# A change to a kernel

A Trainium2 kernel in raw Bass. Each change is traced through the code before it is run; then its result is given, and at the end why.

## The inputs

From the reference program:

~~~python
kernel_name = 'mk_cond_seq_d4_seqx_r2_7553a3'
~~~

The reference program's inputs, by name, type and shape:

~~~text
x: float32 [8, 512, 512]
cond_256: float32 [8, 128]
L0_cond_norm_w: float32 [512, 128]
L0_cond_up_w: float32 [4096, 512]
L0_cond_down_w: float32 [512, 2048]
L1_cond_Wd: float32 [128, 512]
L1_cond_bd: float32 [128]
L1_cond_Wu: float32 [512, 128]
L1_cond_bu: float32 [512]
L1_cond_Wdd: float32 [65536, 128]
L1_cond_bdd: float32 [65536]
L1_cond_Wdu: float32 [65536, 128]
L1_cond_bdu: float32 [65536]
L2_cond_weight: float32 [512]
L2_cond_bias: float32 [512]
L2_cond_lin_w: float32 [512, 128]
L2_cond_lin_b: float32 [512]
L3_cond_attn_gamma_w: float32 [512, 128]
L3_cond_attn_beta_w: float32 [512, 128]
L3_cond_W_q: float32 [512, 512]
L3_cond_W_k: float32 [512, 512]
L3_cond_W_v: float32 [512, 512]
L3_cond_W_o: float32 [512, 512]
L3_cond_attn_alpha_w: float32 [512, 128]
L3_cond_ffn_gamma_w: float32 [512, 128]
L3_cond_ffn_beta_w: float32 [512, 128]
L3_cond_gate_w: float32 [2048, 512]
L3_cond_hidden_w: float32 [2048, 512]
L3_cond_out_w: float32 [512, 2048]
L3_cond_out_b: float32 [512]
L3_cond_ffn_alpha_w: float32 [512, 128]
~~~

## The kernel

This version passes the check below. Parts that the changes do not touch are left out, as marked.

~~~python
from contextlib import ExitStack
import concourse.bass as bass
from concourse import mybir
F32 = mybir.dt.float32
F16 = mybir.dt.float16
BF16 = mybir.dt.bfloat16
ALU = mybir.AluOpType
ACT = mybir.ActivationFunctionType
AX = mybir.AxisListType
P = 128
NB, S, D = 8, 512, 512
C = D // P
FF = 2048
NJ = FF // P
NH, DH = 16, 32
BN = 128
PIECE = 2048
UP_PIECES = 8
# ... lines 19 to 63 left out
def layer0(nc, t, dram):
    with ExitStack() as ctx:
        def sb(name, shape, dt=F32):
            return ctx.enter_context(nc.sbuf_tensor(name, shape, dt))
        def sem(name):
            return ctx.enter_context(nc.semaphore(name))
        up_hi = sb("up_hi", [P, NJ, C, 2 * P], F16)
        up_lo = sb("up_lo", [P, NJ, C, 2 * P], F16)
# ... lines 72 to 77 left out
        h0_hi = sb("h0_hi", [P, C, S], F16)
        h0_lo = sb("h0_lo", [P, C, S], F16)
# ... lines 80 to 89 left out
        hyw_hi = sb("hyw_hi", [P, 2, HALF], F16)
        hyw_lo = sb("hyw_lo", [P, 2, HALF], F16)
        hy_out = sb("hy_out", [P, 2, NB, HY_HALF])
        cond = sb("cond", [P, NB])
        cond_hl = sb("cond_hl", [P, 2 * NB], F16)
        cond_h0 = sb("cond_h0", [P, 2 * NB], F16)
# ... lines 96 to 100 left out
        ps_u = ctx.enter_context(nc.psum_tensor("ps_u", [P, 4, S], F32))
        ps_hy = ctx.enter_context(nc.psum_tensor("ps_hy", [P, 2, S], F32))
        ps_d = ctx.enter_context(nc.psum_tensor("ps_d", [P, S], F32))
        ps_sq = ctx.enter_context(nc.psum_tensor("ps_sq", [P, S], F32))
# ... lines 105 to 160 left out
        with nc.Block() as block:
            @block.sync
            def _(sp):
# ... lines 164 to 166 left out
                for dst, src in ((t["ident"][:], "ident"), (t["pvec"][:], "pvec"), (t["bd"][:], "bd"),
                                 (t["base"][:], "base_w"), (base_b, "base_b")):
                    sp.dma_start(dst, dram[src]).then_inc(const_in, 16)
# ... lines 170 to 243 left out
            def _(pe):
# ... lines 245 to 254 left out
                def hyper(p, k):
# ... lines 256 to 258 left out
                    for m in range(HY_CHUNK):
# ... lines 260 to 263 left out
                        mm = nc.tensor.matmul(out, hyw_lo[:, k % 2, w], cond_h0[:], start=False, stop=True)
                    mm.then_inc(hy_mm, 1)
                def spread(p):
# ... lines 267 to 269 left out
                    for bank, col in ((ps_d, inv_col), (ps_sq, max_col)):
                        for k in range(4):
                            mm = nc.tensor.matmul(bank[:, k * P:(k + 1) * P],
                                                  col[:, k:k + 1].broadcast_to((P, P)), t["ident"][:],
                                                  start=True, stop=True)
                    mm.then_inc(max_spread, 1)
                def down(p, c):
# ... lines 277 to 282 left out
                    for j in range(NJ):
                        mm = nc.tensor.matmul(ps_d[:], down_q[:, j, c * P:(c + 1) * P], q[:, j, :],
                                              start=(j == 0), stop=(j == NJ - 1))
                    mm.then_inc(down_done, 1)
                def turn(b):
                    pe.wait_ge(max_step, MAX_STEPS * b + MAX_STEPS)
                    for k in range(4):
                        mm = nc.tensor.transpose(ps_sq[:, k * P:(k + 1) * P], run_max[:, k * P:(k + 1) * P],
                                                 t["ident"][:])
                    mm.then_inc(max_turned, 1)
                def batch(b, last):
                    first = isinstance(b, int) and b == 0
                    for j in range(NJ):
# ... lines 296 to 301 left out
                        for part in range(2):
                            bank = ps_u[:, 2 * (j % 2) + part, :]
                            for c in range(C):
# ... lines 305 to 310 left out
                                mm = nc.tensor.matmul(bank, lo, h0_hi[:, c, :], start=False, stop=(c == C - 1))
                        mm.then_inc(up_done, 1)
# ... lines 313 to 346 left out
                for j in range(NJ):
                    if j % 4 == 0:
                        pe.wait_ge(q_ready, 4 * (NB - 1) + j // 4 + 1)
                    for c in range(C):
                        mm = nc.tensor.matmul(ps_u[:, c, :], down_q[:, j, c * P:(c + 1) * P], q[:, j, :],
                                              start=(j == 0), stop=(j == NJ - 1))
                        if j == NJ - 1:
                            mm.then_inc(down_done, 1)
            @block.scalar
            def _(act):
# ... lines 357 to 365 left out
                def high_parts(n):
                    if not (isinstance(n, int) and n == 0):
                        act.wait_ge(up_done, NJ * n)
                    for c in range(C):
                        act.wait_ge(hf_done, C * n + (c + 1))
                        nc.scalar.activation(h0_hi[:, c, :], x_next[:, c, :], ACT.Copy).then_inc(hi_done, 1)
# ... lines 372 to 377 left out
                def piece(n):
                    act.wait_ge(ring_in[n % RING], 16 * (n // RING + 1))
                    nc.scalar.activation(up_hi[:, n, :, :].rearrange("p c f -> p (c f)"),
                                         ring[:, n % RING, :], ACT.Copy, scale=UP_SCALE).then_inc(piece_act, 1)
                def hyper_high(p, k):
# ... lines 383 to 385 left out
                    nc.scalar.activation(hyw_hi[:, k % 2, :], ring[:, k % RING, :], ACT.Copy, scale=HW_SCALE)\
# ... lines 387 to 392 left out
                def keep_max(p):
# ... lines 394 to 396 left out
                    nc.scalar.activation(y_max[:], ps_sq[:], ACT.Copy).then_inc(y_max_ready, 1)
                act.wait_ge(consts_set, 5)
                act.wait_ge(condw_in, 32)
                nc.scalar.activation(cond_hl[:, 0:NB], cond[:], ACT.Copy, scale=HC_SCALE).then_inc(cond_split, 1)
                nc.scalar.activation(cond_h0[:, 0:NB], cond[:], ACT.Copy, scale=HC_SCALE).then_inc(cond_split, 1)
                squares(0)
                act.wait_ge(cond_done, 1)
                nc.scalar.activation(t["cn"][:].rearrange("p i c b -> p (i c b)"), ps_hy[:, 0, 0:8 * C * NB],
                                     ACT.Copy).then_inc(cond_out, 1)
# ... lines 406 to 450 left out
            def _(dve):
                def add_squares(n):
# ... lines 453 to 462 left out
                    dve.sem_inc(sumsq_ready, 1)
# ... lines 464 to 472 left out
                def low_parts(n):
                    for c in range(C):
                        dve.wait_ge(hi_done, C * n + (c + 1))
                        nc.vector.tensor_tensor(h0_lo[:, c, :], x_next[:, c, :], h0_hi[:, c, :], ALU.subtract)\
                            .then_inc(h0_ready, 1)
                def piece(n):
                    dve.wait_ge(piece_act, n + 1)
                    nc.vector.scalar_tensor_tensor(out=up_lo[:, n, :, :].rearrange("p c f -> p (c f)"),
                                                   in0=ring[:, n % RING, :], scalar=UP_SCALE,
                                                   in1=up_hi[:, n, :, :].rearrange("p c f -> p (c f)"),
                                                   op0=ALU.mult, op1=ALU.subtract).then_inc(piece_dve, 1)
# ... lines 484 to 503 left out
                def hyper_low(p, k):
                    dve.wait_ge(hyw_hi_done, HY_CHUNKS * p + (k + 1))
                    nc.vector.scalar_tensor_tensor(out=hyw_lo[:, k % 2, :], in0=ring[:, k % RING, :],
                                                   scalar=HW_SCALE, in1=hyw_hi[:, k % 2, :],
                                                   op0=ALU.mult, op1=ALU.subtract).then_inc(hyw_done, 1)
# ... lines 509 to 535 left out
                def quantise(p, g):
# ... lines 537 to 545 left out
                    nc.vector.tensor_scalar(q[:, 4 * g:4 * g + 4, :], part, ROUND, ROUND,
                                            ALU.add, ALU.subtract).then_inc(q_ready, 1)
                def y_chunk(p, c, src):
# ... lines 549 to 554 left out
                    nc.vector.scalar_tensor_tensor(out=y_tmp[:], in0=src, scalar=w_mean127[:],
# ... lines 556 to 559 left out
                nc.vector.scalar_tensor_tensor(out=cond_hl[:, NB:2 * NB], in0=cond[:], scalar=HC_SCALE,
                                               in1=cond_hl[:, 0:NB], op0=ALU.mult, op1=ALU.subtract)\
# ... lines 562 to 647 left out
                    y_chunk(NB - 1, c, ps_u[:, c, :])
def layers123(nc, t, dram):
    with ExitStack() as ctx:
        def sb(name, shape, dt=F32):
            return ctx.enter_context(nc.sbuf_tensor(name, shape, dt))
        def sem(name):
            return ctx.enter_context(nc.semaphore(name))
        w_hi = sb("w_hi", [P, 4, C, D], F16)
        w_lo = sb("w_lo", [P, 4, C, D], F16)
        xa = sb("xa", [P, C, S])
        xr = sb("xr", [P, C, S])
        sq = sb("sq", [P, C, S])
        pair = sb("pair", [P, 2, S])
        total = sb("total", [P, S])
        root_col = sb("root_col", [P, 4])
        invert_col = sb("invert_col", [P, 4])
        mean = sb("mean", [P, P])
        raw = sb("raw", [P, 2 * NB, HY_HALF])
        wb = sb("wb", [P, 2, D])
        dn = sb("dn", [P, S])
        a_hi = sb("a_hi", [P, C, S], F16)
# ... lines 669 to 678 stand in the diff
        o_lo = sb("o_lo", [P, C, S], F16)
        q_max = sb("q_max", [P, 4])
        neg_max = sb("neg_max", [P, 4, 2], F16)
        halves = prob[:].rearrange("p a k s -> p (a k s)").bitcast(F16).rearrange("p (t c s) -> p t c s", t=4, c=C)
        ps_s = ctx.enter_context(nc.psum_tensor("ps_s", [P, 4, S], F32))
        ps_t = ctx.enter_context(nc.psum_tensor("ps_t", [P, 2, S], F32))
        ps_av = ctx.enter_context(nc.psum_tensor("ps_av", [P, S], F32))
        ps_m = ctx.enter_context(nc.psum_tensor("ps_m", [P, S], F32))
        w_in = [sem(f"w_in{i}") for i in range(2)]
        w_hi_done = sem("w_hi_done")
        w_lo_done = sem("w_lo_done")
        presets = sem("presets")
        x1_in = sem("x1_in")
        raw_in = sem("raw_in")
        wb_done = sem("wb_done")
        prep_mm = sem("prep_mm")
        m_free = sem("m_free")
        dn_done = sem("dn_done")
        x2_done = sem("x2_done")
        pair_done = sem("pair_done")
        total_ready = sem("total_ready")
        xc_done = sem("xc_done")
        sq_done = sem("sq_done")
        root_done = sem("root_done")
        inv_done = sem("inv_done")
        x_scaled = sem("x_scaled")
        x3_part = sem("x3_part")
        x3_done = sem("x3_done")
        a_part = sem("a_part")
        a_hi_done = sem("a_hi_done")
        a_done = sem("a_done")
        x3_stored = sem("x3_stored")
        xr_in = sem("xr_in")
        qkv_mm = sem("qkv_mm")
        qkv_hi = sem("qkv_hi")
        qkv_lo = sem("qkv_lo")
        stack_in = sem("stack_in")
        s_ready = sem("s_ready")
        max_half = sem("max_half")
        neg_hi = sem("neg_hi")
        neg_ready = sem("neg_ready")
        row_mm = sem("row_mm")
# ... lines 721 to 730 stand in the diff
        nrm_step = sem("nrm_step")
        nrm_inv = sem("nrm_inv")
        o_hi_done = sem("o_hi_done")
        o_done = sem("o_done")
        out_mm = sem("out_mm")
        x4_done = sem("x4_done")
        x4_stored = sem("x4_stored")
        STACKS = 2 * 4 * 3
        def m_use(b, k, last=False):
            return PREP_STEPS + (NH + PREP_STEPS) * b + PREP_SLOTS[k] + 1 + k
        def m_use_row(b, h, last):
            before = 0 if last else sum(s < h for s in PREP_SLOTS)
            return PREP_STEPS + (NH + PREP_STEPS) * b + h + before
        with nc.Block() as block:
            @block.sync
            def _(sp):
                sp.dma_start(xa[:], dram["y"][0]).then_inc(x1_in, 16)
                sp.dma_start(raw[:], dram["hyper_out"][:, :, :, 0, :].rearrange("a i p m -> p (a i) m"))\
                    .then_inc(raw_in, 16)
                def store_residual(n):
                    sp.wait_ge(a_part, C * n + C)
                    sp.dma_start(dram["x3"][n], xa[:]).then_inc(x3_stored, 16)
                def stack(n):
                    for part, dst, base in ((0, qs, 0), (1, ks, 4)):
                        sp.wait_ge(qkv_lo, 12 * n + base + 4)
                        for r, src in enumerate((0, 1, 0) if part == 0 else (0, 0, 1)):
                            for j in range(4):
                                sp.dma_start(dst[DH * r:DH * r + DH, j:NH:4, :],
                                             halves[DH * j:DH * j + DH, 2 * part + src, :, :])\
                                    .then_inc(stack_in, 16)
                for i in range(4):
                    if i >= 2:
                        sp.wait_ge(w_lo_done, i - 1)
                    sp.dma_start(prob[:, i % 2, :, :], dram["w_attn"][i]).then_inc(w_in[i % 2], 16)
# ... lines 765 to 767 left out
                def batch(b, last):
# ... lines 769 to 771 left out
                    for g in range(4):
                        if g == 3 and not last:
                            store_residual(b + 1)
                        sp.wait_ge(av_copied, NH * b + 4 * g + 4)
                        for i in range(3):
                            for j in range(4):
                                sp.dma_start(nrm[DH * j:DH * j + DH, g % 2, i, :],
                                             av[DH * i:DH * i + DH, g % 2, j, :]).then_inc(nrm_in[g % 2], 16)
                    if not last:
                        stack(b + 1)
                        sp.wait_ge(x3_stored, 16 * b + 32)
                    sp.wait_ge(x4_done, C * b + C)
                    sp.dma_start(dram["x4"][b], xr[:]).then_inc(x4_stored, 16)
                batch(0, False)
                with sp.Fori(1, NB - 1) as b:
                    batch(b, False)
                batch(NB - 1, True)
                sp.wait_ge(x4_stored, 16 * NB)
            @block.gpsimd
            def _(pool):
                nc.gpsimd.memset(mean[:], 1.0 / D).then_inc(presets, 1)
# ... lines 793 to 798 stand in the diff
                        src = xa
                        pool.wait_ge(x2_done, C * n + C)
                    else:
                        src = sq
                        pool.wait_ge(sq_done, 2 * n + k)
                    nc.gpsimd.tensor_tensor(pair[:], src[:, 0:2, :], src[:, 2:4, :], ALU.add).then_inc(pair_done, 1)
                    pool.wait_ge(pair_done, 3 * n + k + 1)
                    nc.gpsimd.tensor_tensor(total[:], pair[:, 0, :], pair[:, 1, :], ALU.add).then_inc(total_ready, 1)
                def normalise(b, g):
                    pool.wait_ge(nrm_in[g % 2], b * (2 * 192) + 192 * (g // 2 + 1))
                    if g >= 1:
                        pool.wait_ge(o_done, C * b + g)
                    n = nrm[:, g % 2, :, :]
                    nc.gpsimd.tensor_tensor(n[:, 0, :], n[:, 0, :], n[:, 1, :], ALU.add).then_inc(nrm_step, 1)
                    pool.wait_ge(nrm_inv, C * b + g + 1)
                    pool.wait_ge(nrm_step, 12 * b + 3 * g + 1)
                    nc.gpsimd.tensor_tensor(n[:, 0, :], n[:, 0, :], n[:, 2, :], ALU.mult).then_inc(nrm_step, 1)
                add_chunks(0, 0)
                add_chunks(0, 1)
                add_chunks(0, 2)
# ... lines 819 to 832 stand in the diff
                        if i in NORM_SLOTS:
                            normalise(b, NORM_SLOTS.index(i))
                    normalise(b, 3)
                batch(0, False)
                with pool.Fori(1, NB - 1) as b:
                    batch(b, False)
                batch(NB - 1, True)
            @block.tensor
            def _(pe):
                def prep(n, k, use):
                    pe.wait_ge(m_free, use)
                    if k == 0:
                        pe.wait_ge(x1_in, n * 16 + 16)
                        pe.wait_ge(wb_done, n + 1)
                        for c in range(C):
                            mm = nc.tensor.matmul(ps_m[:], wb[:, 0, c * P:(c + 1) * P], xa[:, c, :],
                                                  start=(c == 0), stop=(c == C - 1))
                    elif k <= C:
                        pe.wait_ge(dn_done, n + 1)
                        mm = nc.tensor.matmul(ps_m[:], wb[:, 1, (k - 1) * P:k * P], dn[:], start=True, stop=True)
                    elif k == MEAN_STEP:
                        pe.wait_ge(total_ready, 3 * n + 1)
                        mm = nc.tensor.matmul(ps_m[:], mean[:], total[:], start=True, stop=True)
                    elif (k - MEAN_STEP) % 2 == 1:
                        pe.wait_ge(total_ready, 3 * n + 2 + (k - MEAN_STEP) // 2)
                        for i in range(4):
                            mm = nc.tensor.matmul(ps_m[:, i:i + 1], total[:, i * P:(i + 1) * P], mean[:, 0:1],
                                                  start=True, stop=True)
                    else:
                        pe.wait_ge(inv_done, 2 * n + (k - MEAN_STEP) // 2)
                        for i in range(4):
                            mm = nc.tensor.matmul(ps_m[:, i * P:(i + 1) * P],
                                                  invert_col[:, i:i + 1].broadcast_to((P, P)), t["ident"][:],
                                                  start=True, stop=True)
                    mm.then_inc(prep_mm, 1)
                def three_parts(out, pairs):
                    for i, (l_hi, l_lo, r_hi, r_lo) in enumerate(pairs):
# ... lines 870 to 872 left out
                        mm = nc.tensor.matmul(out, l_lo, r_hi, start=False, stop=end)
                    return mm
                def project(n):
                    pe.wait_ge(a_done, n + 1)
                    for m in range(12):
                        i, g = m // 4, m % 4
                        if m >= 4:
                            pe.wait_ge(qkv_lo, 12 * n + m - 3)
# ... lines 881 to 889 left out
                        three_parts(ps_s[:, g, :], pairs).then_inc(qkv_mm, 1)
                def project_out(b, last):
                    pe.wait_ge(o_done, C * b + C)
                    for g in range(C):
                        if last:
                            pe.wait_ge(max_half, 2 * NH * NB)
                        else:
                            pe.wait_ge(qkv_lo, 12 * b + 12 + 9 + g)
                        cols = slice(g * P, (g + 1) * P)
                        three_parts(ps_s[:, g, :], [(w_hi[:, 3, c, cols], w_lo[:, 3, c, cols], o_hi[:, c, :],
                                                     o_lo[:, c, :]) for c in range(C)]).then_inc(out_mm, 1)
                def attend(b, last):
                    pe.wait_ge(stack_in, (16 * STACKS) * b + 16 * STACKS)
                    pe.wait_ge(qkv_lo, 12 * b + 12)
                    if not (isinstance(b, int) and b == 0):
                        pe.wait_ge(x4_done, C * b)
                    for i in range(NH + 3):
                        if i < NH:
                            for f in range(2):
                                if i >= 1:
                                    pe.wait_ge(max_half, (2 * NH) * b + 2 * i - 1 + f)
                                for qb in (2 * f, 2 * f + 1):
                                    mm = nc.tensor.matmul(ps_s[:, qb, :], qs[0:3 * DH, i, qb * P:(qb + 1) * P],
                                                          ks[0:3 * DH, i, :], start=True, stop=True)
                                mm.then_inc(s_ready, 1)
                        if i - 1 in PREP_SLOTS and not last:
                            k = PREP_SLOTS.index(i - 1)
                            prep(b + 1, k, m_use(b, k))
                        for f in range(2):
                            if 1 <= i <= NH:
                                h = i - 1
                                if f == 0:
                                    pe.wait_ge(row_ready, NH * b + h + 1)
                                for kb in (2 * f, 2 * f + 1):
                                    if not (isinstance(b, int) and (b * NH + h) * 4 + kb < 2):
                                        pe.wait_ge(exp_done, (4 * NH) * b + 4 * h + kb - 1)
# ... lines 926 to 946 stand in the diff
                            for qb in range(4):
# ... lines 948 to 954 stand in the diff
                project(0)
                def batch(b, last):
                    attend(b, last)
                    if not last:
                        project(b + 1)
                    project_out(b, last)
                batch(0, False)
                with pe.Fori(1, NB - 1) as b:
                    batch(b, False)
                batch(NB - 1, True)
            @block.scalar
            def _(act):
                def relu(n):
                    act.wait_ge(prep_mm, PREP_STEPS * n + 1)
                    nc.scalar.activation(dn[:], ps_m[:], ACT.Relu, bias=t["bd"][:]).then_inc(dn_done, 1)
                    act.wait_ge(dn_done, n + 1)
                    act.sem_inc(m_free, 1)
                def squares(n, k):
                    if k == 0:
                        act.wait_ge(xc_done, n + 1)
                    else:
                        act.wait_ge(x3_done, n + 1)
                    nc.scalar.activation(sq[:], xa[:], ACT.Square).then_inc(sq_done, 1)
                def root(n, k):
                    act.wait_ge(prep_mm, PREP_STEPS * n + MEAN_STEP + 2 + 2 * k)
                    nc.scalar.activation(root_col[:], ps_m[:, 0:4], ACT.Sqrt, bias=t["eps5" if k == 0 else "eps6"][:])\
                        .then_inc(root_done, 1)
                    act.wait_ge(root_done, 2 * n + k + 1)
                    act.sem_inc(m_free, 1)
                def a_high(n):
                    act.wait_ge(a_part, C * n + C)
# ... lines 986 to 1000 stand in the diff
                    nc.scalar.activation(o_hi[:, g, :], nrm[:, g % 2, 0, :], ACT.Copy).then_inc(o_hi_done, 1)
                def weights_high(i):
                    act.wait_ge(w_in[i % 2], 16 * (i // 2 + 1))
                    nc.scalar.activation(w_hi[:, i, :, :], prob[:, i % 2, :, :], ACT.Copy, scale=W_SCALE)\
                        .then_inc(w_hi_done, 1)
                relu(0)
                weights_high(0)
                squares(0, 0)
                weights_high(1)
                root(0, 0)
                weights_high(2)
                squares(0, 1)
                weights_high(3)
                root(0, 1)
                a_high(0)
                act.wait_ge(w_lo_done, 4)
                project(0)
                def batch(b, last):
                    if not last:
                        act.wait_ge(x3_stored, 16 * b + 16)
                        act.dma_start(xa[:], dram["y"][b + 1]).then_inc(x1_in, 16)
                        act.wait_ge(wb_done, b + 1)
                        act.dma_start(raw[:], dram["hyper_out"][:, :, :, b + 1, :].rearrange("a i p m -> p (a i) m"))\
                            .then_inc(raw_in, 16)
                    for i in range(NH + 3):
                        if not last:
                            if i - 1 in SQUARE_SLOTS:
                                squares(b + 1, SQUARE_SLOTS.index(i - 1))
                            if i == HIGH_SLOT:
                                a_high(b + 1)
                        if 1 <= i <= NH:
# ... lines 1032 to 1040 stand in the diff
                            h = i - 3
                            act.wait_ge(av_mm, NH * b + h + 1)
                            if h % 4 == 0 and not (isinstance(b, int) and b * NH + h < 8):
                                act.wait_ge(nrm_step, 12 * b + (3 * (h // 4) - 3))
                            nc.scalar.activation(av[:, (h // 4) % 2, h % 4, :], ps_av[0:3 * DH, :], ACT.Copy)\
                                .then_inc(av_copied, 1)
                        if not last:
                            if i - 1 == PREP_SLOTS[0]:
                                relu(b + 1)
                            if i - 1 in PREP_SLOTS[MEAN_STEP + 1::2]:
                                root(b + 1, (PREP_SLOTS.index(i - 1) - MEAN_STEP) // 2)
                        if i < NH:
                            act.wait_ge(row_mm, NH * b + i + 1)
                            nc.scalar.activation(qs[3 * DH:3 * DH + 2, i, :], ps_m[0:2, :], ACT.Copy)\
                                .then_inc(row_ready, 1)
                            act.wait_ge(row_ready, NH * b + i + 1)
                            act.sem_inc(m_free, 1)
                        if 1 <= i <= NH:
                            h = i - 1
# ... lines 1060 to 1067 stand in the diff
                        project(b + 1)
                    o_high(b, 3)
                batch(0, False)
                with act.Fori(1, NB - 1) as b:
                    batch(b, False)
                batch(NB - 1, True)
            @block.vector
            def _(dve):
                def adapter_weights(n):
                    dve.wait_ge(raw_in, n * 16 + 16)
                    if not (isinstance(n, int) and n == 0):
                        dve.wait_ge(prep_mm, PREP_STEPS * (n - 1) + MEAN_STEP)
                    nc.vector.scalar_tensor_tensor(out=wb[:].rearrange("p a d -> p (a d)"),
                                                   in0=raw[:].rearrange("p a m -> p (a m)"),
                                                   scalar=0.1 / (HW_SCALE * HC_SCALE),
                                                   in1=t["base"][:].rearrange("p a d -> p (a d)"),
                                                   op0=ALU.mult, op1=ALU.add).then_inc(wb_done, 1)
                def adapter_out(n, c):
                    dve.wait_ge(prep_mm, PREP_STEPS * n + c + 2)
                    nc.vector.scalar_tensor_tensor(out=xa[:, c, :], in0=ps_m[:], scalar=t["pvec"][:, PV_BU, c:c + 1],
                                                   in1=xa[:, c, :], op0=ALU.add, op1=ALU.add).then_inc(x2_done, 1)
                    dve.wait_ge(x2_done, C * n + c + 1)
                    dve.sem_inc(m_free, 1)
                def centre(n):
# ... lines 1092 to 1096 left out
                    dve.sem_inc(m_free, 1)
# ... lines 1098 to 1102 left out
                def scale_by_inverse(n, k):
                    dve.wait_ge(prep_mm, PREP_STEPS * n + MEAN_STEP + 3 + 2 * k)
                    dst = xa if k == 0 else sq
                    nc.vector.tensor_tensor(dst[:], xa[:], ps_m[:].unsqueeze(1).broadcast_to((P, C, S)), ALU.mult)\
                        .then_inc(x_scaled, 1)
                    dve.wait_ge(x_scaled, 2 * n + k + 1)
                    dve.sem_inc(m_free, 1)
                def condition(n, k):
                    dst = xa if k == 0 else sq
                    for c in range(C):
                        if k == 0:
                            scale, bias = t["w2"][:, c:c + 1], t["tar"][:, c, bass.ds(n, 1)]
                        else:
                            scale, bias = t["cn"][:, CN_AG, c, bass.ds(n, 1)], t["cn"][:, CN_AB, c, bass.ds(n, 1)]
                        nc.vector.tensor_scalar(dst[:, c, :], dst[:, c, :], scale, bias, ALU.mult, ALU.add)\
                            .then_inc(x3_part if k == 0 else a_part, 1)
                    if k == 0:
                        dve.wait_ge(x3_part, C * n + C)
                        dve.sem_inc(x3_done, 1)
                def a_low(n):
                    dve.wait_ge(a_hi_done, n + 1)
# ... lines 1124 to 1130 stand in the diff
                        else:
                            dst, hi = vs[:, m % 4, :, DH:2 * DH], vs[:, m % 4, :, 0:DH]
                            src = src.rearrange("p (h d) -> p h d", d=DH)
                        nc.vector.scalar_tensor_tensor(out=dst, in0=src, scalar=1.0 / W_SCALE, in1=hi,
                                                       op0=ALU.mult, op1=ALU.subtract).then_inc(qkv_lo, 1)
                def norm_inverse(b, g):
                    dve.wait_ge(nrm_in[g % 2], b * (2 * 192) + 192 * (g // 2 + 1))
                    nc.vector.reciprocal(nrm[:, g % 2, 2, :], nrm[:, g % 2, 2, :])\
                        .then_inc(nrm_inv, 1)
                def o_low(b, g):
                    dve.wait_ge(o_hi_done, C * b + g + 1)
                    nc.vector.tensor_tensor(o_lo[:, g, :], nrm[:, g % 2, 0, :], o_hi[:, g, :], ALU.subtract)\
                        .then_inc(nrm_step, 1)
                    dve.wait_ge(nrm_step, 12 * b + 3 * g + 3)
                    dve.sem_inc(o_done, 1)
                adapter_weights(0)
                def weights_low(i):
                    dve.wait_ge(w_hi_done, i + 1)
                    nc.vector.scalar_tensor_tensor(out=w_lo[:, i, :, :], in0=prob[:, i % 2, :, :], scalar=W_SCALE,
                                                   in1=w_hi[:, i, :, :], op0=ALU.mult, op1=ALU.subtract)\
                        .then_inc(w_lo_done, 1)
# ... lines 1152 to 1166 left out
                def batch(b, last):
                    for i in range(NH + 2):
                        if i < NH:
                            for f in range(2):
                                dve.wait_ge(s_ready, (2 * NH) * b + 2 * i + f + 1)
                                if f == 0 and not (isinstance(b, int) and b * NH + i < 1):
                                    dve.wait_ge(neg_ready, NH * b + i)
                                nc.vector.tensor_reduce(q_max[:, 2 * f:2 * f + 2], ps_s[:, 2 * f:2 * f + 2, :],
                                                        AX.X, ALU.max).then_inc(max_half, 1)
                            dve.wait_ge(max_half, (2 * NH) * b + 2 * i + 2)
                            if not (isinstance(b, int) and b * NH + i < 1):
                                dve.wait_ge(row_mm, NH * b + i)
                            nc.vector.tensor_scalar(neg_max[:, :, 0], q_max[:], -1.0 / MAX_SCALE, None, ALU.mult)\
                                .then_inc(neg_hi, 1)
                            dve.wait_ge(neg_hi, NH * b + i + 1)
                            nc.vector.scalar_tensor_tensor(out=neg_max[:, :, 1], in0=q_max[:],
                                                           scalar=-1.0 / MAX_SCALE, in1=neg_max[:, :, 0],
                                                           op0=ALU.mult, op1=ALU.subtract).then_inc(neg_ready, 1)
                        if not last:
                            if i - 1 in PREP_SLOTS[1:5]:
                                adapter_out(b + 1, PREP_SLOTS.index(i - 1) - 1)
                            if i - 1 == PREP_SLOTS[5]:
                                centre(b + 1)
                            if i - 1 in PREP_SLOTS[MEAN_STEP + 1::2]:
# ... lines 1191 to 1205 stand in the diff
                            if i - 1 in SCALE_SLOTS:
                                condition(b + 1, SCALE_SLOTS.index(i - 1))
                            if i - 1 == HIGH_SLOT:
                                a_low(b + 1)
                        if i in NORM_SLOTS:
                            norm_inverse(b, NORM_SLOTS.index(i))
                        if i - 1 in NORM_SLOTS:
                            o_low(b, NORM_SLOTS.index(i - 1))
                    norm_inverse(b, 3)
                    if not last:
                        project(b + 1)
                    o_low(b, 3)
                    dve.wait_ge(xr_in, b * 16 + 16)
                    for c in range(C):
                        dve.wait_ge(out_mm, C * b + c + 1)
                        nc.vector.scalar_tensor_tensor(out=xr[:, c, :], in0=ps_s[:, c, :],
                                                       scalar=t["cn"][:, CN_AA, c, bass.ds(b, 1)],
                                                       in1=xr[:, c, :], op0=ALU.mult, op1=ALU.add)\
                            .then_inc(x4_done, 1)
                batch(0, False)
                with dve.Fori(1, NB - 1) as b:
                    batch(b, False)
                batch(NB - 1, True)
def layer3_ffn(nc, t, dram):
    with ExitStack() as ctx:
        def sb(name, shape, dt=F32):
            return ctx.enter_context(nc.sbuf_tensor(name, shape, dt))
        def sem(name):
            return ctx.enter_context(nc.semaphore(name))
        gh_hi = sb("gh_hi", [P, NJ, C, 2 * P], F16)
        gh_lo = sb("gh_lo", [P, NJ, C, 2 * P], F16)
        out_hi = sb("out_hi", [P, NJ, D], F16)
        out_lo = sb("out_lo", [P, NJ, D], F16)
# ... lines 1239 to 1241 left out
        f_hi = sb("f_hi", [P, C, S], F16)
        f_lo = sb("f_lo", [P, C, S], F16)
# ... lines 1244 to 1248 left out
        g_hi = sb("g_hi", [P, NJ, S], F16)
        g_lo = sb("g_lo", [P, NJ, S], F16)
        ps_u = ctx.enter_context(nc.psum_tensor("ps_u_c", [P, 4, S], F32))
        ps_o = ctx.enter_context(nc.psum_tensor("ps_o", [P, 2, S], F32))
        ps_sq = ctx.enter_context(nc.psum_tensor("ps_sq_c", [P, S], F32))
# ... lines 1254 to 1277 left out
        with nc.Block() as block:
            @block.sync
            def _(sp):
                sp.dma_start(x_next[:], dram["x4"][0]).then_inc(x_next_in, 16)
                for n in range(FFN_PIECES):
                    if n >= FFN_RING:
                        sp.wait_ge(piece_lo, n - FFN_RING + 1)
                    src = dram["gate_hidden"][n] if n < UP_PIECES else dram["out_w"][n - UP_PIECES]
                    sp.dma_start(ring[:, n % FFN_RING, :], src).then_inc(ring_in[n % FFN_RING], 16)
# ... lines 1287 to 1301 left out
            def _(pe):
# ... lines 1303 to 1307 left out
                def batch(b, last):
                    pe.wait_ge(f_ready, C * b + C)
                    for j in range(NJ):
# ... lines 1311 to 1314 left out
                        for part in range(2):
                            bank = ps_u[:, 2 * (j % 2) + part, :]
                            for c in range(C):
# ... lines 1318 to 1321 left out
                                mm = nc.tensor.matmul(bank, lo, f_hi[:, c, :], start=False, stop=(c == C - 1))
                        mm.then_inc(pair_done, 1)
                    if not last:
                        sum_squares(b + 1)
                    for c in range(C):
# ... lines 1327 to 1330 left out
                        for j in range(NJ):
# ... lines 1332 to 1338 left out
                            mm = nc.tensor.matmul(ps_o[:, c % 2, :], lo, g_hi[:, j, :], start=False,
                                                  stop=(j == NJ - 1))
                        mm.then_inc(out_done, 1)
# ... lines 1342 to 1346 left out
            def _(act):
# ... lines 1348 to 1355 left out
                def high_parts(n):
                    for c in range(C):
                        act.wait_ge(f_done, C * n + c + 1)
                        nc.scalar.activation(f_hi[:, c, :], tmp[:, c % 2, :], ACT.Copy).then_inc(f_hi_done, 1)
# ... lines 1360 to 1363 left out
                def piece(n):
                    act.wait_ge(ring_in[n % FFN_RING], 16 * (n // FFN_RING + 1))
                    dst = (gh_hi[:, 2 * n:2 * n + 2, :, :].rearrange("p j c f -> p (j c f)") if n < UP_PIECES else
                           out_hi[:, 4 * (n - UP_PIECES):4 * (n - UP_PIECES) + 4, :].rearrange("p j d -> p (j d)"))
                    nc.scalar.activation(dst, ring[:, n % FFN_RING, :], ACT.Copy, scale=W_SCALE)\
# ... lines 1369 to 1374 left out
                def batch(b, last):
                    for j in range(NJ + 1):
# ... lines 1377 to 1382 left out
                        if j >= 1:
# ... lines 1384 to 1386 left out
                            nc.scalar.activation(g_hi[:, j - 1, :], g[:, (j - 1) % 2, :], ACT.Copy)\
# ... lines 1388 to 1400 left out
            def _(dve):
                def add_squares(n):
# ... lines 1403 to 1410 left out
                    dve.sem_inc(sumsq_ready, 1)
                def normalise(n):
# ... lines 1413 to 1415 left out
                    for c in range(C + 1):
# ... lines 1417 to 1425 left out
                        if c >= 1:
                            dve.wait_ge(f_hi_done, C * n + c)
                            nc.vector.tensor_tensor(f_lo[:, c - 1, :], tmp[:, (c - 1) % 2, :],
                                                    f_hi[:, c - 1, :], ALU.subtract).then_inc(f_ready, 1)
                def piece(n):
# ... lines 1431 to 1435 left out
                    nc.vector.scalar_tensor_tensor(out=part(gh_lo, out_lo), in0=ring[:, n % FFN_RING, :],
                                                   scalar=W_SCALE, in1=part(gh_hi, out_hi),
                                                   op0=ALU.mult, op1=ALU.subtract).then_inc(piece_lo, 1)
# ... lines 1439 to 1442 left out
                def batch(b, last):
                    for j in range(NJ + 1):
# ... lines 1445 to 1451 left out
                        if j >= 1:
                            dve.wait_ge(g_hi_done, NJ * b + j)
                            nc.vector.tensor_tensor(g_lo[:, j - 1, :], g[:, (j - 1) % 2, :], g_hi[:, j - 1, :],
                                                    ALU.subtract).then_inc(g_ready, 1)
# ... lines 1456 to 1477 left out
def program(nc, ins, out):
    dram = dict(zip(INPUTS, ins))
    dram["out"] = out
    dram["y"] = nc.dram_tensor("y", [NB, P, C, S], F32, kind="Internal").ap()
    dram["x3"] = nc.dram_tensor("x3", [NB, P, C, S], F32, kind="Internal").ap()
    dram["x4"] = nc.dram_tensor("x4", [NB, P, C, S], F32, kind="Internal").ap()
    dram["hyper_out"] = nc.dram_tensor("hyper_out", [NB, 2, P, NB, HY_HALF], F32, kind="Internal").ap()
    with ExitStack() as ctx:
        t = {}
        for name, shape in (("ident", [P, P]), ("ones", [P, P]), ("eps6", [P, 1]), ("eps5", [P, 1]),
                            ("pvec", [P, 5, C]), ("bd", [P, 1]), ("base", [P, 2, D]), ("ident16", [P, P]),
                            ("cn", [P, 8, C, NB]), ("tar", [P, C, NB]), ("w2", [P, C]), ("outb", [P, C, NB])):
            t[name] = ctx.enter_context(nc.sbuf_tensor(name, shape, F16 if name == "ident16" else F32))
# ... lines 1491 to 1542 left out
~~~

## The check

Each version is built for the chip and then run in the instruction-level simulator with its race detector on. The run must end, and the outputs must be finite and agree with the reference within bounds. A version can fail by a data race, a semaphore race, a deadlock, NaN or inf, wrong values, a read of memory that it has not written, or a refusal by the build. The simulator fills memory that was never written with NaN and refuses most reads of bytes that still belong to an earlier tile. The race detector takes semaphore waits and drains, with what follows from them, as order. Queue order serves between TensorE's matmuls and transposes, except in the row-tile case below; on another engine it does not order a compute instruction's write after an earlier compute instruction's read, whatever the distance. It also counts as data races, when nothing orders them, two engines on one PSUM bank and 32-partition quadrant, reads included; two matmuls from different row tiles of one tiling mode into one bank and quadrant; and two Pool instructions in which different Q7 cores both read or both write the same 16 partitions, the cores being counted from each operand's start partition. A wait on an engine's compute instruction covers its earlier compute instructions. Most reads of SBUF or PSUM bytes last written under another tensor's name are refused, padding included.

## Change 1, to the kernel above

~~~diff
--- before.py
+++ after.py
@@ -669,10 +669,11 @@
         a_lo = sb("a_lo", [P, C, S], F16)
         qs = sb("qs", [P, NH, S], F16)
         ks = sb("ks", [P, NH, S], F16)
-        vs = sb("vs", [P, 4, NH, 3 * DH], F16)
+        vs = sb("vs", [P, 2, NH, 3 * DH], F16)
+        vf = sb("vf", [P, 2, NH, 3 * DH])
         prob = sb("prob", [P, 2, 4, S])
-        p_hi = sb("p_hi", [P, 2, 4, S], F16)
-        p_lo = sb("p_lo", [P, 2, 4, S], F16)
+        p_hi = sb("p_hi", [P, 2, 2, S], F16)
+        p_lo = sb("p_lo", [P, 2, 2, S], F16)
         av = sb("av", [3 * DH, 2, 4, S])
         nrm = sb("nrm", [P, 2, 3, S])
         o_hi = sb("o_hi", [P, C, S], F16)
@@ -721,10 +722,9 @@
         row_ready = sem("row_ready")
         t_ready = sem("t_ready")
         exp_done = sem("exp_done")
-        p_hi_act = sem("p_hi_act")
-        p_hi_dve = sem("p_hi_dve")
-        p_lo_pool = sem("p_lo_pool")
-        p_lo_dve = sem("p_lo_dve")
+        p_hi_done = sem("p_hi_done")
+        p_lo_done = sem("p_lo_done")
+        av_half = sem("av_half")
         av_mm = sem("av_mm")
         av_copied = sem("av_copied")
         nrm_in = [sem(f"nrm_in{i}") for i in range(2)]
@@ -793,6 +793,10 @@
                 pool.wait_ge(presets, 1)
                 nc.gpsimd.memset(vs[:, :, :, 2 * DH:3 * DH], 1.0).then_inc(presets, 1)
                 pool.wait_ge(presets, 2)
+                nc.gpsimd.memset(vf[:, :, :, DH:2 * DH], 0.0).then_inc(presets, 1)
+                pool.wait_ge(presets, 3)
+                nc.gpsimd.memset(vf[:, :, :, 2 * DH:3 * DH], 1.0).then_inc(presets, 1)
+                pool.wait_ge(presets, 4)
                 nc.gpsimd.memset(ks[3 * DH:P, :, :], MAX_SCALE).then_inc(presets, 1)
                 def add_chunks(n, k):
                     if k == 0:
@@ -819,14 +823,11 @@
                 def batch(b, last):
                     for i in range(2, NH + 2):
                         h = i - 2
-                        pool.wait_ge(p_hi_act, NH * b + h + 1)
+                        pool.wait_ge(p_hi_done, NH * b + (h + 1))
                         if not (isinstance(b, int) and b * NH + h < 2):
-                            pool.wait_ge(av_mm, NH * b + h - 1)
-                        nc.gpsimd.tensor_tensor(p_lo[:, h % 2, 0:2, :], prob[:, h % 2, 0:2, :],
-                                                p_hi[:, h % 2, 0:2, :], ALU.subtract).then_inc(p_lo_pool, 1)
-                        pool.wait_ge(p_hi_dve, NH * b + h + 1)
-                        nc.gpsimd.tensor_tensor(p_lo[:, h % 2, 2, :], prob[:, h % 2, 2, :],
-                                                p_hi[:, h % 2, 2, :], ALU.subtract).then_inc(p_lo_pool, 1)
+                            pool.wait_ge(av_mm, NH * b + (h - 1))
+                        nc.gpsimd.tensor_tensor(p_lo[:, h % 2, :, :], prob[:, h % 2, 0:2, :],
+                                                p_hi[:, h % 2, :, :], ALU.subtract).then_inc(p_lo_done, 1)
                         if not last:
                             if i in SUM_SLOTS:
                                 add_chunks(b + 1, SUM_SLOTS.index(i))
@@ -926,21 +927,24 @@
                                     nc.tensor.matmul(ps_t[:, kb % 2, :], ks[0:3 * DH + 2, h, kb * P:(kb + 1) * P],
                                                      qs[0:3 * DH + 2, h, :], start=True, stop=True)\
                                         .then_inc(t_ready, 1)
-                            if i >= 3:
+                            if i >= 3 and f == 0:
                                 h = i - 3
-                                if f == 0:
-                                    pe.wait_ge(p_lo_pool, (2 * NH) * b + 2 * h + 2)
-                                    pe.wait_ge(p_lo_dve, NH * b + h + 1)
-                                    if not (isinstance(b, int) and b * NH + h < 1):
-                                        pe.wait_ge(av_copied, NH * b + h)
-                                for kb in (2 * f, 2 * f + 1):
+                                if not (isinstance(b, int) and b * NH + h < 1):
+                                    pe.wait_ge(av_copied, NH * b + h)
+                                for kb in (2, 3):
+                                    mm = nc.tensor.matmul(ps_av[0:3 * DH, :], vf[:, kb - 2, h, :],
+                                                          prob[:, h % 2, kb, :], start=(kb == 2), stop=False)
+                                mm.then_inc(av_half, 1)
+                            if i >= 3 and f == 1:
+                                h = i - 3
+                                pe.wait_ge(p_lo_done, NH * b + (h + 1))
+                                for kb in (0, 1):
                                     v = vs[:, kb, h, :]
                                     nc.tensor.matmul(ps_av[0:3 * DH, :], v, p_hi[:, h % 2, kb, :],
-                                                     start=(kb == 0), stop=False)
+                                                     start=False, stop=False)
                                     mm = nc.tensor.matmul(ps_av[0:3 * DH, :], v, p_lo[:, h % 2, kb, :],
-                                                          start=False, stop=(kb == 3))
-                                if f == 1:
-                                    mm.then_inc(av_mm, 1)
+                                                          start=False, stop=(kb == 1))
+                                mm.then_inc(av_mm, 1)
                         if i < NH:
                             pe.wait_ge(neg_ready, NH * b + i + 1)
                             pe.wait_ge(m_free, m_use_row(b, i, last))
@@ -948,7 +952,7 @@
                                 mm = nc.tensor.matmul(ps_m[0:2, qb * P:(qb + 1) * P], neg_max[:, qb, :],
                                                       t["ident16"][:], start=True, stop=True)
                             mm.then_inc(row_mm, 1)
-                pe.wait_ge(presets, 3)
+                pe.wait_ge(presets, 5)
                 for k in range(PREP_STEPS):
                     prep(0, k, k)
                 pe.wait_ge(w_lo_done, 4)
@@ -986,15 +990,15 @@
                     nc.scalar.activation(a_hi[:], sq[:], ACT.Copy).then_inc(a_hi_done, 1)
                 def project(n):
                     if not (isinstance(n, int) and n == 0):
-                        act.wait_ge(p_lo_pool, (2 * NH) * n)
-                        act.wait_ge(p_lo_dve, NH * n)
+                        act.wait_ge(av_mm, NH * n)
                     for m in range(12):
                         act.wait_ge(qkv_mm, 12 * n + m + 1)
                         if m < 8:
                             dst, src = halves[:, 2 * (m // 4), m % 4, :], ps_s[:, m % 4, :]
                         else:
-                            dst = vs[:, m % 4, :, 0:DH]
-                            src = ps_s[:, m % 4, :].rearrange("p (h d) -> p h d", d=DH)
+                            kb = m - 8
+                            dst = vs[:, kb, :, 0:DH] if kb < 2 else vf[:, kb - 2, :, 0:DH]
+                            src = ps_s[:, kb, :].rearrange("p (h d) -> p h d", d=DH)
                         nc.scalar.activation(dst, src, ACT.Copy, scale=1.0 / W_SCALE).then_inc(qkv_hi, 1)
                 def o_high(b, g):
                     act.wait_ge(nrm_step, 12 * b + 3 * g + 2)
@@ -1032,9 +1036,8 @@
                             h = i - 1
                             for kb in range(4):
                                 act.wait_ge(t_ready, (4 * NH) * b + 4 * h + kb + 1)
-                                if kb == 0 and not (isinstance(b, int) and b * NH + h < 2):
-                                    act.wait_ge(p_lo_pool, (2 * NH) * b + 2 * h - 2)
-                                    act.wait_ge(p_lo_dve, NH * b + h - 1)
+                                if kb % 2 == 0 and not (isinstance(b, int) and b * NH + h < 2):
+                                    act.wait_ge(p_lo_done if kb == 0 else av_half, NH * b + (h - 1))
                                 nc.scalar.activation(prob[:, h % 2, kb, :], ps_t[:, kb % 2, :], ACT.Exp,
                                                      scale=SCORE_SCALE).then_inc(exp_done, 1)
                         if i >= 3:
@@ -1060,8 +1063,8 @@
                             act.wait_ge(exp_done, (4 * NH) * b + 4 * h + 2)
                             if not (isinstance(b, int) and b * NH + h < 2):
                                 act.wait_ge(av_mm, NH * b + h - 1)
-                            nc.scalar.activation(p_hi[:, h % 2, 0:2, :], prob[:, h % 2, 0:2, :], ACT.Copy)\
-                                .then_inc(p_hi_act, 1)
+                            nc.scalar.activation(p_hi[:, h % 2, :, :], prob[:, h % 2, 0:2, :], ACT.Copy)\
+                                .then_inc(p_hi_done, 1)
                         if i - 1 in NORM_SLOTS:
                             o_high(b, NORM_SLOTS.index(i - 1))
                     if not last:
@@ -1124,7 +1127,11 @@
                     nc.vector.tensor_tensor(a_lo[:], sq[:], a_hi[:], ALU.subtract).then_inc(a_done, 1)
                 def project(n):
                     for m in range(12):
-                        dve.wait_ge(qkv_hi, 12 * n + m + 1)
+                        dve.wait_ge(qkv_hi, 12 * n + (m + 1))
+                        if m >= 10:
+                            dve.wait_ge(qkv_lo, 12 * n + m)
+                            dve.sem_inc(qkv_lo, 1)
+                            continue
                         src = ps_s[:, m % 4, :]
                         if m < 8:
                             dst, hi = halves[:, 2 * (m // 4) + 1, m % 4, :], halves[:, 2 * (m // 4), m % 4, :]
@@ -1191,15 +1198,6 @@
                                 inverse(b + 1, (PREP_SLOTS.index(i - 1) - MEAN_STEP) // 2)
                             if i - 1 in SCALE_SLOTS:
                                 scale_by_inverse(b + 1, SCALE_SLOTS.index(i - 1))
-                        if i >= 2:
-                            h = i - 2
-                            if not (isinstance(b, int) and b * NH + h < 2):
-                                dve.wait_ge(av_mm, NH * b + h - 1)
-                            dve.wait_ge(exp_done, (4 * NH) * b + 4 * h + 4)
-                            nc.vector.tensor_copy(p_hi[:, h % 2, 2:4, :], prob[:, h % 2, 2:4, :]).then_inc(p_hi_dve, 1)
-                            dve.wait_ge(p_hi_dve, NH * b + h + 1)
-                            nc.vector.tensor_tensor(p_lo[:, h % 2, 3, :], prob[:, h % 2, 3, :], p_hi[:, h % 2, 3, :],
-                                                    ALU.subtract).then_inc(p_lo_dve, 1)
                         if not last:
                             if i == 0:
                                 adapter_weights(b + 1)
~~~

### Trace

1. The diff, hunk by hunk.
 - Tensors: `vs` goes from 4 to 2 key blocks, F32 `vf` [P,2,NH,96] is new, and `p_hi`/`p_lo` go from 4 to 2 key blocks.
 - Semaphores: `p_hi_act`, `p_hi_dve`, `p_lo_pool`, `p_lo_dve` become `p_hi_done`, `p_lo_done`, `av_half`.
 - Pool presets: two `vf` memsets are added.
 - Pool batch: one subtract over blocks 0:2.
 - PE attend: F32 matmuls `vf` x `prob` for blocks 2,3 in f=0, then F16 ones for blocks 0,1 in f=1.
 - PE presets wait: 3 becomes 5.
 - ScalarE project: wait on `av_mm`, with blocks 2,3 going to `vf`.
 - ScalarE exp: guards at kb 0 and 2.
 - ScalarE `p_hi`: renamed and reshaped.
 - VectorE project: m=10,11 only increment `qkv_lo`.
 - VectorE batch: the split block is removed.

2. Space and indices. `vs` drops from 12288 to 6144 bytes, `vf` adds 12288, and `p_hi` and `p_lo` drop 4096 each. The net is -2048, so space shrinks. `vs[:, m % 4, ...]` on VectorE is reached only for m=8,9, indices 0,1; ScalarE uses `kb < 2` for `vs` and `kb - 2` for `vf`; PE uses `vs` with kb 0,1. All are in bounds.

3. Presets. The mean memset gives 1, `vs` ones 2, `vf` zeros 3, `vf` ones 4, `ks` 5, each chained by a wait on the one before. PE waits 5. `vf` columns 0:DH come from ScalarE, DH:2DH are zeros, 2DH:3DH ones, so all 96 stationary columns are written. The ScalarE writes touch other bytes than the memsets.

4. Does PE see `vf`? `attend` waits `qkv_lo` at 12b+12. VectorE at m=11 first waits `qkv_hi` at 12n+12, which ScalarE raises on the last `vf` write, so the order is carried.

5. Can the sequencer increments of `qkv_lo` overtake m=9? At n=0, m=10 waits `qkv_lo` 10, reached only when m=9's instruction completes, then makes 11; m=11 waits 11 and makes 12. One engine raises the semaphore in a forced sequence, so each value has one meaning. PE's waits, such as `12 * n + m - 3` and `12 * b + 12 + 9 + g`, still mean that ScalarE has finished with the `ps_s` bank: values 11 and 12 follow `qkv_hi` 11 and 12.

6. Does PE read `prob` blocks 2,3 only after the exps? The new f=0 branch has no `exp_done` wait of its own. At b=0, i=3, the score matmul for head 2 at kb=1 comes first in the same f=0 trip and waits `exp_done` 4·2+1-1=8, so heads 0 and 1 are complete; the product reads head 0. At i=10, head 9's kb=1 waits 36, covering heads 0 to 8; the product reads head 7. At i=17 the score block is gone, but i=16 waited 60, covering heads 0 to 14; the product reads head 14.

7. At i=18 the product reads head 15, which needs `exp_done` 64, while the largest wait so far was 62 (kb=3 at i=16). Is that a race on blocks 2,3? The branch waits `av_copied` at NH·b+15. ScalarE issues that copy, of head 14, in its trip i=17, after all four exps of head 15 in trip i=16. A wait on an engine's compute instruction covers its earlier compute instructions, so this wait covers them. Skipping `av_copied` happens only at b=0, h=0, already covered by `exp_done` 8.

8. Overwriting `prob`. For head h the kb=0 exp waits `p_lo_done` NH·b+h-1, so Pool's subtract of head h-2 is done, and Pool had waited `p_hi_done`, which covers ScalarE's own read of that slot. The kb=2 exp waits `av_half` NH·b+h-1, so PE's reads of blocks 2,3 of head h-2 are done. At h=2 both values are 1. For b=1, h=0 both are 15, head 14 of the batch before, slot 0. Blocks 2,3 have no other reader in attention once the VectorE block is gone.

9. The `halves` view aliases `prob`. ScalarE's `project(b+1)` waits `av_mm` NH·(b+1). Head 15's `av_mm` follows both F32 reads and PE's `p_lo_done` 16, hence Pool's reads too. VectorE's low halves follow `qkv_hi`. The stacking DMAs read `halves`; PE waits `stack_in` before any `t_ready`, and the next exp waits `t_ready`. The overwrite is ordered both ways.

10. `p_hi` and `p_lo` slots: both writers wait `av_mm` NH·b+h-1, so head h-2's products are complete. PE waits `p_lo_done` NH·b+h+1 before f=1, which carries `p_hi_done` as well. At h=0, b=0 that is 1.

11. PSUM accumulation. `ps_av` fills one bank. The group opens at kb=2 with `start=True` and everything later has `start=False`; between the halves PE writes only `ps_t`. The Trainium skill's PSUM page says `first_mm` clears only the bank written, so the open group survives, and matmuls complete in program order. ScalarE's copy waits `av_mm`, and the next group waits `av_copied`.

12. Operand rules: `vf` and `prob` are both F32, with 96 stationary columns and 512 output columns. Passing lines already multiply F32 `wb` by F32 `xa` at 512 columns. Pool touches SBUF only.

13. Can it deadlock? In trip i ScalarE's exp kb=2 of head i-1 needs `av_half` of head i-3. PE issues that after score blocks 0,1, which need exps of head i-2 and `row_ready` of head i-1, and after `av_copied` of head i-4, all made in ScalarE's trip i-1. PE's f=1 needs exps 0,1 of head i-1, which wait only for `p_lo_done` of head i-3; its `p_hi` came in trip i-2. ScalarE's `av` copy then needs PE's f=1. Every edge points backwards.

14. Waits lost with the removed VectorE block: `av_mm`, `exp_done` and `p_hi_dve`. The printed VectorE writers keep their own waits: `q_max` on `neg_ready`, `neg_max` on `row_mm`, `scale_by_inverse` on `prep_mm`, `a_low` on `a_hi_done`. Some neighbours' bodies are left out.

15. Values: rows 0:32 get high parts plus full v, rows 32:64 low parts plus zero, rows 64:96 the sums over all four blocks. `normalise` adds the first two groups and multiplies by the inverse, so the result is the same sum with F32 factors for half the keys.

16. Nothing found fails. The riskiest access is PE's read of head 15's `prob` blocks 2,3 at i=18, closed by `pe.wait_ge(av_copied, NH * b + h)`. The forecast is a pass.

Verdict before the run: it passes the check (chance of passing: 90 in 100).

### Result

The version passed the check.

## Why change 1 passed

A near version failed with a semaphore race:

~~~text
SemaphoreRace: DVE (I-9828) increments semaphore 180:qkv_lo from 10 to 11 and is not ordered after SP (I-5281)'s wait for it >= 8, which can be met by DVE (I-9822) (incremented it to 8) and also by this update: on hardware the wait may pass after either.
~~~

From that version to this one:

~~~diff
--- before.py
+++ after.py
@@ -1130,4 +1130,5 @@
                         dve.wait_ge(qkv_hi, 12 * n + (m + 1))
                         if m >= 10:
+                            dve.wait_ge(qkv_lo, 12 * n + m)
                             dve.sem_inc(qkv_lo, 1)
                             continue
~~~

The place most easily broken is VectorE's `project`. For m=10 and 11 the subtraction is gone, and `dve.sem_inc(qkv_lo, 1)` counts in its stead. The PSUM page gives the rule: a sequencer instruction waits only until earlier ones are dispatched, so its increment can fire before they complete.

`dve.wait_ge(qkv_hi, 12 * n + (m + 1))` does not close that gap. At n=0, m=10 it needs ScalarE's 11th copy, which needs PE's matmul for m=10, and PE waited only `qkv_lo` 7 (`12 * n + m - 3`). The subtractions for m=7, 8 and 9 may still be running, so a bare increment could be the one that makes 8.

SP's `stack` waits for 8 (`12 * n + base + 4`, base 4) before copying `halves` into `ks`. The near version's message says this: SP's wait for >= 8 can be met by I-9822, likely the m=7 subtraction, and also by I-9828's update from 10 to 11. On a chip SP might copy a low half not yet written (not run).

`dve.wait_ge(qkv_lo, 12 * n + m)`, the only differing line, holds m=10 until 10 and m=11 until 11, so 8 has one meaning.

The trace in hindsight. The forecast was right. Step 5 decided it: the forced values 10, 11, 12 on `qkv_lo` are what the near version lacked. It did not name SP's wait for 8 as the one at risk.

Step 13 says the exps "wait only for `p_lo_done` of head i-3". False: each exp also has `act.wait_ge(t_ready, ...)`. Those matmuls stand in PE's f=0 part of the same trip, so no cycle forms.

Step 14 rests partly on neighbours' bodies left out. The pass settles that doubt for the simulator, and those about head 15's `prob` reads and the `halves` reuse.

To carry over. When a compute instruction's completion increment is replaced by a sequencer `sem_inc` on the same semaphore, check, for every other engine's wait for a lower count on that semaphore, that the `sem_inc` is ordered after that wait or after the increments that the wait counts; a wait for that engine's previous count gives the latter.
